# A change to a kernel

A Trainium2 kernel in raw Bass. Each change is traced through the code before it is run; then its result is given, and at the end why.

## The inputs

The reference program's inputs, by name, type and shape:

~~~text
L0_attn_x: float32 [8, 512, 128]
L0_attn_q_proj_weight: float32 [128, 128]
L0_attn_k_proj_weight: float32 [128, 128]
L0_attn_v_proj_weight: float32 [128, 128]
L0_attn_o_proj_weight: float32 [128, 128]
L0_ffn_router_w: float32 [64, 128]
L0_ffn_e_bias: float32 [64]
L0_ffn_Wg: float32 [64, 128, 64]
L0_ffn_Wu: float32 [64, 128, 64]
L0_ffn_Wd: float32 [64, 64, 128]
L0_ffn_SWg: float32 [128, 128]
L0_ffn_SWu: float32 [128, 128]
L0_ffn_SWd: float32 [128, 128]
~~~

## The kernel

This version passes the check below. Parts that the changes do not touch are left out, as marked.

~~~python
import math
from contextlib import ExitStack
import concourse.bass as bass
from concourse import mybir
# ... lines 5 to 11 stand in the diff
P = 128
B, S, D = 8, 512, 128
NH, C = 16, 8
NT = S // P
E, I = 64, 64
PAIRS = E * I // P
SHARED = 0
UNITS = PAIRS + 1
# ... lines 20 to 26 stand in the diff
HG = 4
GROUPS = NH // HG
RING = 8
STACK_PAIRS = NH // 2
# ... lines 31 to 39 stand in the diff
FOUND = 1.0e38
HEAD_COLS = 1280
KB_AT = (0, 512, 1024, 896)
ST_PARTS = ((0,), (1, 3), (2,))
# ... lines 44 to 51 stand in the diff
MOE_EVEN = dict(u=0.6, a=0.25, b=0.85, d=2.9, h=1.6)
MOE_ODD = dict(u=0.65, a=0.15, b=0.7, d=2.95, h=0.9, hi=1.9, lo=2.0)
FINISH = dict(fin=1.95, finT=2.45, ln=(2.45, 2.5, 2.75), finx=3.75)
# ... lines 55 to 74 stand in the diff
    coef_at = tail_at + tail["tk"] + tk_pace * TK_STEPS + tail["coefT"]
    out.append((coef_at, "coefT", 0))
    out += [(max(moe_place("h", UNITS + 2 * j - 3) - UNITS, coef_at) + 0.1, "c", j) for j in range(2)]
    return out
# ... lines 79 to 83 left out
STEADY = attention_places(*STEADY_ARGS, HEAD, GROUP, TAIL)
PACKED = {n: attention_places(*args, PACKED_HEAD, PACKED_GROUP, PACKED_TAIL) for n, args in enumerate(PACKED_ARGS)}
# ... lines 86 to 90 left out
def moe_places():
    out = []
    for u in range(UNITS):
# ... lines 94 to 96 left out
        if u != SHARED:
            out.append((moe_place("h", u), "h", u))
    for j in range(2, PAIRS // 2):
        out.append((moe_place("h", 2 * j - 2) + 0.05, "c", j))
# ... lines 101 to 103 left out
def order(first_step, last_step, batches):
    out = []
    for n in batches:
        for at, kind, i in STEADY:
            if first_step <= math.floor(n + max((at - BEYOND) / UNITS, -2)) <= last_step:
                out.append((n * UNITS + at, kind, n, i))
        if first_step <= n <= last_step:
            out += [(n * UNITS + at, kind, n, i) for at, kind, i in moe_places()]
    return [(kind, n, i) for _, kind, n, i in sorted(out, key=lambda x: x[0])]
def prologue_order():
    here = set(order(-2, -1, range(B)))
    out = [(at, kind, n, i) for n in PACKED for at, kind, i in PACKED[n] if (kind, n, i) in here]
    assert len(out) == len(here)
    out += [(at, "wld", 0, j) for j, at in enumerate(WEIGHT_LOADS)]
    out += [(at, "chunk", 0, j) for j, at in enumerate(WEIGHT_SPLITS)]
    return [(kind, n, i) for _, kind, n, i in sorted(out, key=lambda x: x[0])]
BANK_SM = ("q", "k", "v", "mx", "mT")
BANK_O = ("pv", "ot", "attT", "oproj", "x1T", "router", "coefT", "finT")
LN = ("oproj", "finT")
class Segment:
    def __init__(self, tasks):
        self.tasks = tasks
        self.numbers = {}
        for kinds in (BANK_SM, BANK_O, LN, ("q", "k")) + tuple((k,) for k in {t[0] for t in tasks}):
            here = [t for t in tasks if t[0] in kinds]
            self.numbers[kinds] = {t: n + 1 for n, t in enumerate(here)}
    def nth(self, kinds, task):
        return self.numbers.get(kinds, {}).get(task, 0)
    def last(self, kinds, task):
        here = [t for t in self.tasks[:self.tasks.index(task)] if t[0] in kinds]
        return here[-1] if here else None
    def total(self, kinds):
        return len(self.numbers.get(kinds, {}))
# ... lines 137 to 144 stand in the diff
        def sb(name, shape, dt=F32):
            return ctx.enter_context(nc.sbuf_tensor(name, shape, dt))
        def bank(name):
            return ctx.enter_context(nc.psum_tensor(name, [P, 512], F32))
        def sem(name):
            return ctx.enter_context(nc.semaphore(name))
# ... lines 151 to 154 left out
        sgu_hi, sgu_lo = sb("sgu_hi", [P, 2 * P], F32R), sb("sgu_lo", [P, 2 * P], F32R)
        sd_sb = sb("sd_sb", [P, D])
        wq_sb, wk_sb, wv_sb, wo_sb = (sb(f"w{n}_sb", [P, D]) for n in "qkvo")
# ... lines 158 to 177 stand in the diff
        att = sb("att", [P, NT, D])
        y = sb("y", [P, NT, D])
        stats = sb("stats", [P, NT, 6])
# ... lines 181 to 183 left out
        x1 = sb("x1", [P, 2, NT, D])
        x1T = sb("x1T", [P, S])
# ... lines 186 to 200 left out
        w_sum = sb("w_sum", [P, NT])
        x1_hi, x1_lo = sb("x1_hi", [P, 2, S], F32R), sb("x1_lo", [P, 2, S], F32R)
        hid = sb("hid", [P, 3, S])
# ... lines 204 to 210 stand in the diff
        x_in = sem("x_in")
        xtok_in = sem("xtok_in")
# ... lines 213 to 219 stand in the diff
        maxrows_in = [sem(f"maxrows_in{g}") for g in range(GROUPS)]
        st_full, exp_done = sem("st_full"), sem("exp_done")
        probs_ready = sem("probs_ready")
        var_done, rstd_done, x1_done = sem("var_done"), sem("rstd_done"), sem("x1_done")
        x1hi_done, coef_done = sem("x1hi_done"), sem("coef_done")
        coef_stored = sem("coef_stored")
        c_in = [sem(f"c_in{j}") for j in range(2)]
        g_full, u_full, d_full = sem("g_full"), sem("u_full"), sem("d_full")
        tanh_done, a_done, b_done = sem("tanh_done"), sem("a_done"), sem("b_done")
        h_done = sem("h_done")
        hidhi_done = sem("hidhi_done")
        low_done = sem("low_done")
        acc_free = sem("acc_free")
        out_ready, out_stored = sem("out_ready"), sem("out_stored")
        dve_step = sem("dve_step")
        wq_in, wkv_in = sem("wq_in"), sem("wkv_in")
        w_in = sem("w_in")
        id_in = sem("id_in")
        split_in = [sem(f"split_in{j}") for j in range(5)]
        hi_done = sem("hi_done")
        lo_done = sem("lo_done")
        waiting_free = sem("waiting_free")
        zero_done = sem("zero_done")
        const_done = sem("const_done")
        wide, narrow = E * I // 2, E * I // 4
        waiting = probs[:, :, :].rearrange("p h c -> p (h c)")
        coef_flat = coef_b[:, :, :, :].rearrange("p a j t -> p (a j t)")
        chunks = [(SWgu, sgu_hi[:, :], sgu_lo[:, :], hid[:, 0, 0:2 * P], 0),
                  (Wg[:, 0:wide], wg_hi[:, 0:wide], wg_lo[:, 0:wide], waiting[:, 0:wide], 1),
                  (Wu[:, 0:wide], wu_hi[:, 0:wide], wu_lo[:, 0:wide], waiting[:, wide:2 * wide], 2)]
        for src, hi, lo, parts in ((Wg, wg_hi, wg_lo, (2, 3)), (Wu, wu_hi, wu_lo, (2, 3)), (Wd, wd_hi, wd_lo, (0, 1))):
            for part in parts:
                cols, half = slice(part * narrow, (part + 1) * narrow), part % 2
                chunks.append((src[:, cols], hi[:, cols], lo[:, cols],
                               coef_flat[:, half * narrow:(half + 1) * narrow], 3 + half))
        assert len(chunks) == CHUNKS
        small = [(wo_sb, woT), (rw_sb, rwT), (bias_sb, bias.unsqueeze(0).to_broadcast([P, E])),
                 (sd_sb, SWd), (wd_sb, Wd[:, PAIRS // 2 * D:])]
        block = ctx.enter_context(nc.Block())
        def after(eng, seg, s, kinds, task, per=1):
            n = seg.nth(kinds, task)
            if n:
                eng.wait_ge(s, n * per)
        def bank_free(eng, seg, s, kinds, task, banks=1):
            n = seg.nth(kinds, task) - banks
            if n > 0:
# ... lines 266 to 271 stand in the diff
            return sum(t[0] == "rs" and t[2] % RING_PAIRS == j % RING_PAIRS and (t[1], t[2]) <= (n, j)
                       for t in seg.tasks)
        @block.sync
        def _(sp):
            sp.dma_start(wq_sb[:, :], wqT).then_inc(wq_in, 16)
# ... lines 277 to 283 stand in the diff
                    task = (kind, n, i)
                    par = n % 2
                    if kind == "wld":
                        place = chunks[i][4]
                        if i - 2 >= SPLIT_BY_DVE:
                            sp.wait_ge(lo_done, i - 2 - SPLIT_BY_DVE + 1)
                        sp.dma_start(chunks[i][3], chunks[i][0]).then_inc(split_in[place], 16)
                    if kind == "ld":
                        after(sp, seg, sm_full, BANK_SM, ("v", n - 1, 0))
                        sp.dma_start(xT_sb[:, :], xT[n]).then_inc(x_in, 16)
# ... lines 294 to 299 stand in the diff
                    if kind == "rs" and (n, i) == (0, 1):
                        for dst, src in small:
                            sp.dma_start(dst[:, :], src).then_inc(w_in, 16)
# ... lines 303 to 332 stand in the diff
                    if kind == "c":
                        after(sp, seg, coef_stored, ("coefT",), ("coefT", n, 0), 16)
                        before = ("h", n, 2 * i - 2) if i >= 2 else ("h", n - 1, UNITS - 3 + 2 * i)
                        after(sp, seg, h_done, ("h",), before)
# ... lines 337 to 344 stand in the diff
                pe.matmul(psum[:, :], hi, x1_hi[:, par, :], start=True, stop=False)
                pe.matmul(psum[:, :], hi, x1_lo[:, par, :], start=False, stop=False)
                return pe.matmul(psum[:, :], lo, x1_hi[:, par, :], start=False, stop=True)
            def tasks(seg):
                for kind, n, i in seg.tasks:
                    task = (kind, n, i)
                    par = n % 2
                    if kind in BANK_SM:
                        bank_free(pe, seg, sm_free, BANK_SM, task, banks=2)
                        sm = sm_of(seg, task)
                    if kind in BANK_O:
                        bank_free(pe, seg, ob_free, BANK_O, task)
# ... lines 357 to 360 left out
                    if kind == "pv" and (n, i) == (0, 0):
                        pe.wait_ge(w_in, 16 * len(small))
                    if kind == "mx" and (n, i) == (0, 0):
                        pe.wait_ge(const_done, CONSTS)
                        pe.wait_ge(zero_done, 2)
                    if kind in ("q", "k"):
                        after(pe, seg, x_in, ("ld",), ("ld", n, 0), 16)
                        w = wq_sb if kind == "q" else wk_sb
                        pe.matmul(sm[:, :], w[:, :], xT_sb[:, :], start=True, stop=True).then_inc(sm_full, 1)
                    if kind == "v":
                        for t in range(NT):
                            mm = pe.matmul(sm[:, t * P:(t + 1) * P], xT_sb[:, t * P:(t + 1) * P], wv_sb[:, :],
                                           start=True, stop=True)
                        mm.then_inc(sm_full, 1)
# ... lines 375 to 405 stand in the diff
                        for kb in range(NT):
                            wide = S - kb * P
                            for j in range(HG):
                                c0 = (HG * i + j) * VW
                                mm = pe.matmul(ob[32 * j:32 * j + 32, kb * P:S], v_sb[:, par, kb, c0:c0 + 32],
                                               probs[:, j, KB_AT[kb]:KB_AT[kb] + wide],
                                               start=(kb == 0), stop=(kb == NT - 1))
                        mm.then_inc(ob_full, 1)
                    if kind == "ot" or kind == "attT" or kind == "x1T" or kind == "finT":
                        if kind == "x1T":
                            after(pe, seg, x1_done, ("x1",), ("x1", n, 0))
                        if kind == "finT":
                            after(pe, seg, acc_free, ("fin",), ("fin", n, 0))
                        for t in range(NT):
                            src = {"ot": ev[:, t * P:(t + 1) * P], "attT": att[:, t, :],
                                   "x1T": x1[:, par, t, :], "finT": ev[:, t * P:(t + 1) * P]}[kind]
                            mm = pe.transpose(ob[:, t * P:(t + 1) * P], src, id_sb[:, :])
                        mm.then_inc(ob_full, 1)
                    if kind == "oproj" or kind == "router":
                        lhs, rhs, wide = (ev, wo_sb, D) if kind == "oproj" else (x1T, rw_sb, E)
                        for t in range(NT):
                            mm = pe.matmul(ob[:, t * wide:(t + 1) * wide], lhs[:, t * P:(t + 1) * P], rhs[:, :],
                                           start=True, stop=True)
                        mm.then_inc(ob_full, 1)
                    if kind == "coefT":
                        after(pe, seg, coef_done, ("coefT",), task)
                        for t in range(NT):
                            mm = pe.transpose(ob[0:E, t * P:(t + 1) * P], chosen[:, t, :], id_sb[:, :])
                        mm.then_inc(ob_full, 1)
                    if kind == "g":
# ... lines 436 to 439 left out
                        split_products(pg, hi, lo, par).then_inc(g_full, 1)
                    if kind == "u":
# ... lines 442 to 444 left out
                        split_products(pu, hi, lo, par).then_inc(u_full, 1)
                    if kind == "d":
                        if i == SHARED:
                            after(pe, seg, acc_free, ("fin",), ("fin", n - 1, 0))
                        first, last = i == 0, i == UNITS - 1
# ... lines 450 to 456 left out
                        else:
# ... lines 458 to 462 left out
                            pe.matmul(acc[:, :], w, hid[:, i % 3, :], start=first, stop=last).then_inc(d_full, 1)
            tasks(ALL)
        @block.scalar
        def _(act):
            def tasks(seg):
                for kind, n, i in seg.tasks:
                    task = (kind, n, i)
                    par = n % 2
                    if kind == "chunk":
                        _, hi, _, place, at = chunks[i]
                        act.wait_ge(split_in[at], 16 * sum(c[4] == at for c in chunks[:i + 1]))
                        act.activation(hi, place, ACT.Copy).then_inc(hi_done, 1)
                    if kind in ("q", "k"):
                        after(act, seg, sm_full, BANK_SM, task)
                        after(act, seg, parts_stored, ("q", "k"), ("k", n - 1, 0), 16 * PARTS)
                        act.activation(qk_parts[:, kind == "k", 0, :], sm_of(seg, task)[:, :], ACT.Copy)\
                            .then_inc(part1_done, 1)
                    if kind == "st":
                        h, part = divmod(i, 3)
                        after(act, seg, st_full, ("st",), task)
                        if (n, i) == (0, 0):
                            act.wait_ge(waiting_free, SPLIT_BY_DVE)
                        if part == 0 and h % HG == 0:
                            before = ("pv", n, h // HG - 1) if h else ("pv", n - 1, GROUPS - 1)
# ... lines 487 to 493 stand in the diff
                        act.activation(ev[:, :], ob[:, :], ACT.Copy).then_inc(ob_free, 1)
                    if kind == "x1T":
                        after(act, seg, ob_full, BANK_O, task)
# ... lines 497 to 499 left out
                        act.activation(x1_hi[:, par, :], ob[:, :], ACT.Copy).then_inc(x1hi_done, 1)
# ... lines 501 to 507 left out
                    if kind == "g":
                        after(act, seg, g_full, ("g",), task)
                        before = (n, i - 3) if i >= 3 else (n - 1, UNITS + i - 3)
                        if split_down(before[1]):
                            after(act, seg, low_done, ("lo",), ("lo", *before))
                        else:
                            after(act, seg, d_full, ("d",), ("d", *before))
                        act.activation(hid[:, i % 3, :], pg[:, :], ACT.Tanh, scale=0.5).then_inc(tanh_done, 1)
                    if kind == "hi":
                        after(act, seg, h_done, ("h",), ("h", n, i))
                        before = seg.last(("hi",), task)
                        if before:
                            after(act, seg, d_full, ("d",), ("d", *before[1:]))
                        act.activation(hid_hi[:, :], hid[:, i % 3, :], ACT.Copy).then_inc(hidhi_done, 1)
                    if kind == "fin":
                        after(act, seg, d_full, ("d",), ("d", n, UNITS - 1))
                        after(act, seg, ob_full, BANK_O, seg.last(("ot", "oproj", "finT"), task))
                        act.activation(ev[:, :], acc[:, :], ACT.Copy).then_inc(acc_free, 1)
# ... lines 526 to 536 stand in the diff
                    if kind == "chunk" and i >= SPLIT_BY_DVE:
# ... lines 538 to 556 stand in the diff
                        for diagonal in (blocks[:, 0:5:4, :], blocks[:, 7:9, :]):
                            ins = pool.affine_select(out=diagonal, in_=diagonal, compare_op=ALU.is_ge, fill=0.0,
                                                     base=0, pattern=[[0, 2], [1, P]], channel_multiplier=-1)
# ... lines 560 to 564 left out
                    if kind == "h":
                        after(pool, seg, b_done, ("b",), ("b", n, i))
                        half, j = divmod(i - 1, 2)
                        many = sum(t[0] == "c" and (t[1], t[2]) <= (n, half) and t[2] % 2 == half % 2
                                   for t in seg.tasks)
                        if many and seg.nth(("c",), ("c", n, half)):
                            pool.wait_ge(c_in[half % 2], 16 * many)
                        pool.tensor_tensor(hid[:, i % 3, :], hid[:, i % 3, :], coef_b[:, half % 2, j, :], ALU.mult)\
                            .then_inc(h_done, 1)
                    if kind == "lo":
                        after(pool, seg, hidhi_done, ("hi",), ("hi", n, i))
                        pool.tensor_tensor(hid_lo[:, :], hid[:, i % 3, :], hid_hi[:, :].bitcast(F32),
                                           ALU.subtract).then_inc(low_done, 1)
            tasks(ALL)
        @block.vector
        def _(dve):
            steps = [0]
            last_of = {}
            def done(ins, chain):
                steps[0] += 1
                ins.then_inc(dve_step, 1)
                last_of[chain] = steps[0]
# ... lines 587 to 593 stand in the diff
            def add_residual(seg, task, x_in):
                after(dve, seg, ob_full, BANK_O, task)
                dve.tensor_tensor(y[:, :, :].rearrange("p t d -> p (t d)"), ob[:, :],
                                  x_in.rearrange("p t d -> p (t d)"), ALU.add).then_inc(ob_free, 1)
            def norm_step(seg, i, task):
                if i == 0:
# ... lines 600 to 602 left out
                    done(last, "ln")
                elif i == 1:
                    ready("ln")
                    for t in range(NT):
                        last = dve.bn_aggr(mv[:, t, :], stats[:, t, :])
                    done(last, "ln")
                else:
                    ready("ln")
                    dve.tensor_scalar(var_eps[:, :], mv[:, :, 1], EPS, None, ALU.add).then_inc(var_done, 1)
            def normalise(seg, task, dst, s):
                after(dve, seg, rstd_done, LN, task)
                for t in range(NT):
                    last = dve.tensor_scalar(dst[:, t, :], y[:, t, :], mv[:, t, 0:1], rstd[:, t:t + 1],
                                             ALU.subtract, ALU.mult)
# ... lines 617 to 633 left out
            def routing_step(i):
# ... lines 635 to 637 left out
                elif i == 1:
                    last = dve.tensor_tensor(sfc[:, :].rearrange("p (t e) -> p t e", t=NT), th[:, :, :],
                                             bias_sb[:, :].unsqueeze(1).to_broadcast([P, NT, E]), ALU.add)
                elif i == 2:
                    dve.tensor_tensor(pair_hi[:, :], *pairs_of(sfc, NT * E), ALU.max)
                    last = dve.tensor_tensor(pair_lo[:, :], *pairs_of(sfc, NT * E), ALU.min)
# ... lines 644 to 651 left out
                elif i == 7:
                    last = dve.tensor_tensor(gs[:, :, 0:NG], pair_hi[:, 0:NT * NG].rearrange("p (t g) -> p t g", t=NT),
# ... lines 654 to 662 left out
                elif i == 12:
                    last = dve.tensor_tensor(sfc_groups, sfc_groups, g_mask[:, :, :].rearrange("p t g -> p (t g)")
# ... lines 665 to 670 left out
                elif i == 15:
                    last = dve.scalar_tensor_tensor(chosen[:, :, :], chosen[:, :, :], FOUND, th[:, :, :],
                                                    ALU.is_ge, ALU.mult)
                elif i == 16:
                    last = dve.reduce_sum(w_sum[:, :], chosen[:, :, :], AX_X)
                elif i == 17:
                    last = dve.tensor_scalar(w_sum[:, :], w_sum[:, :], 1e-20, None, ALU.add)
                elif i == 18:
                    last = dve.reciprocal(w_sum[:, :], w_sum[:, :])
                else:
                    dve.scalar_tensor_tensor(chosen[:, :, :], chosen[:, :, :], 0.5 * ROUTE_SCALE,
                                             w_sum[:, :].unsqueeze(2).to_broadcast([P, NT, E]),
                                             ALU.mult, ALU.mult).then_inc(coef_done, 1)
                    return
                done(last, "tk")
            def tasks(seg):
                steps[0] = 0
                last_of.clear()
                for kind, n, i in seg.tasks:
                    task = (kind, n, i)
                    par = n % 2
                    if kind == "chunk" and i < SPLIT_BY_DVE:
                        _, hi, lo, place, _ = chunks[i]
                        dve.wait_ge(hi_done, i + 1)
# ... lines 695 to 715 stand in the diff
                            ones = v_sb[:, half, :, 0:NH * VW].rearrange("p t (h e) -> p t h e", e=VW)[:, :, :, C]
                            last = dve.memset(ones, 1.0)
                        last.then_inc(const_done, 1)
                    if kind == "v":
                        after(dve, seg, sm_full, BANK_SM, task)
                        after(dve, seg, ob_full, BANK_O, ("pv", n - 2, GROUPS - 1))
                        dst = v_sb[:, par, :, 0:NH * VW].rearrange("p t (h e) -> p t h e", e=VW)[:, :, :, 0:C]
                        dve.tensor_copy(dst, sm_of(seg, task)[:, :].rearrange("p (t h c) -> p t h c", t=NT, c=C))\
                            .then_inc(sm_free, 1)
                    if kind == "mx":
                        h, part = divmod(i, 3)
                        after(dve, seg, sm_full, BANK_SM, task)
                        col = 0
                        for qb in MX_PARTS[part]:
                            wide = (qb + 1) * P
                            last = dve.tensor_tensor_reduce(
# ... lines 732 to 763 stand in the diff
                        o = ob[:, :].rearrange("p (t j e) -> p t j e", j=HG, e=32)
                        done(dve.reciprocal(rden[:, :, :], o[:, :, :, C]), "on")
                    if kind == "on":
                        ready("on")
                        o = ob[:, :].rearrange("p (t j e) -> p t j e", j=HG, e=32)
                        dst = att[:, :, i * HG * C:(i + 1) * HG * C].rearrange("p t (j c) -> p t j c", c=C)
# ... lines 770 to 776 stand in the diff
                    if kind == "x1":
                        normalise(seg, ("oproj", n, 0), x1[:, par], x1_done)
                    if kind == "x1T":
                        after(dve, seg, x1hi_done, ("x1T",), task)
                        dve.tensor_tensor(x1_lo[:, par, :], ob[:, :], x1_hi[:, par, :].bitcast(F32),
                                          ALU.subtract).then_inc(ob_free, 1)
                    if kind == "tk":
                        if i == 0:
                            after(dve, seg, ob_free, BANK_O, ("router", n, 0))
                        else:
                            ready("tk")
                        routing_step(i)
                    if kind == "a":
                        after(dve, seg, tanh_done, ("g",), ("g", n, i))
                        dve.scalar_tensor_tensor(hid[:, i % 3, :], hid[:, i % 3, :], 1.0, pg[:, :],
                                                 ALU.add, ALU.mult).then_inc(a_done, 1)
                    if kind == "b":
                        after(dve, seg, a_done, ("a",), ("a", n, i))
                        after(dve, seg, u_full, ("u",), ("u", n, i))
                        if i == SHARED:
                            ins = dve.scalar_tensor_tensor(hid[:, i % 3, :], hid[:, i % 3, :], 0.5, pu[:, :],
                                                           ALU.mult, ALU.mult)
                        else:
                            ins = dve.tensor_tensor(hid[:, i % 3, :], hid[:, i % 3, :], pu[:, :], ALU.mult)
                        ins.then_inc(b_done, 1)
# ... lines 802 to 808 stand in the diff
    import numpy as np
    import concourse.bacc as bacc
    from concourse.bass_utils import run_bass_kernel_spmd
    a = {k.removeprefix("L0_attn_").removeprefix("L0_ffn_"): np.asarray(v) for k, v in inputs.items()}
    quads = {k: a[k].reshape(E // 4, 2, 2, *a[k].shape[1:]) for k in ("Wg", "Wu", "Wd")}
    arrays = {
        "x": a["x"].reshape(B * S, D),
        "xT": a["x"].transpose(0, 2, 1),
        **{f"w{n}T": a[f"{n}_proj_weight"].reshape(NH, C, D).transpose(1, 0, 2).reshape(D, D).T for n in "qk"},
# ... lines 818 to 822 left out
        "SWgu": np.concatenate([a["SWg"], a["SWu"]], axis=1), "SWd": a["SWd"],
        "ident": np.eye(P, dtype=np.float32),
        "causal": np.where(np.arange(S)[None, :] > np.arange(P)[:, None] + S - P, -BIG, 0.0).astype(np.float32),
# ... lines 826 to 828 left out
    aps = {k: nc.dram_tensor(f"in_{k}", v.shape, mybir.dt.from_np(v.dtype), kind="ExternalInput").ap()
           for k, v in arrays.items()}
    out = nc.dram_tensor("out_0", (B * S, D), F32, kind="ExternalOutput").ap()
# ... lines 832 to 834 left out
~~~

## The check

Each version is built for the chip and then run in the instruction-level simulator with its race detector on. The run must end, and the outputs must be finite and agree with the reference within bounds. A version can fail by a data race, a semaphore race, a deadlock, NaN or inf, wrong values, a read of memory that it has not written, or a refusal by the build. The simulator fills memory that was never written with NaN and refuses most reads of bytes that still belong to an earlier tile.

## Change 1, to the kernel above

~~~diff
--- before.py
+++ after.py
@@ -5,7 +5,6 @@
 F32 = mybir.dt.float32
 F32R = mybir.dt.float32r
 BF16 = mybir.dt.bfloat16
-U32 = mybir.dt.uint32
 ALU = mybir.AluOpType
 ACT = mybir.ActivationFunctionType
 AX_X = mybir.AxisListType.X
@@ -20,7 +19,7 @@
 NG = 8
 GE = E // NG
 TK_STEPS = 20
-CONSTS = 5
+CONSTS = 3
 TOPG = 4
 ROUTE_SCALE = 2.5
 EPS = 1e-5
@@ -31,9 +30,10 @@
 RING_PAIRS = RING // 2
 SPLIT_BY_DVE = 3
 CHUNKS = 9
-PARTS = 3
+PARTS = 2
 QK_ROWS = PARTS * PARTS * C
-STACK = 96
+ROWS = QK_ROWS + PARTS
+TILE = 64
 VW = C + 1
 VPAD = NH * VW + 32 - VW
 BIG = 3.0e38
@@ -44,8 +44,8 @@
 MX_PARTS = ((0, 1), (2,), (3,))
 HEAD = dict(mx=(0.1, 0.43, 0.75), st=(0.15, 0.25, 0.7), mask=0.82)
 PACKED_HEAD = dict(mx=(0.1, 0.28, 0.75), st=(0.2, 0.2, 0.6), mask=0.92)
-GROUP = dict(mn=(-0.22, -0.15, 0.02, 0.14), mT=0.42, pv=0.05, ot=0.67, on=0.99)
-PACKED_GROUP = dict(mn=(-0.22, -0.2, -0.13, 0.19), mT=0.42, pv=0.1, ot=0.57, on=1.19)
+GROUP = dict(mn=(-0.22, 0.02), mT=0.42, pv=0.05, ot=0.67, on=0.99)
+PACKED_GROUP = dict(mn=(-0.2, 0.0), mT=0.42, pv=0.1, ot=0.57, on=1.19)
 TAIL = dict(attT=0.45, oproj=1.1, ln=(1.25, 1.25, 1.35), x1=2.25, x1T=3.15, router=4.15, tk=4.15, coefT=0.6)
 PACKED_TAIL = dict(attT=0.9, oproj=0.9, ln=(1.7, 1.7, 1.8), x1=2.7, x1T=3.7, router=4.15, tk=4.15,
                    coefT=0.8)
@@ -55,20 +55,22 @@
 def attention_places(max_at, st_at, pace, proj_at, stack_at, tail_at, tk_pace, head, group, tail):
     out = [(proj_at - 3.4, "ld", 0), (proj_at, "q", 0), (proj_at + 1, "k", 0), (proj_at + 2, "v", 0),
            (tail_at - 4, "ldtok", 0)]
-    for step in range(2):
-        out += [(proj_at + 0.5 + 0.4 * step, "qsplit", step), (proj_at + 1.5 + 0.4 * step, "ksplit", step)]
+    out += [(proj_at + 0.5, "qlo", 0), (proj_at + 1.5, "klo", 0)]
     for g in range(GROUPS):
         last = HG * (g + 1) * pace
         out += [(max_at + last + group["mT"] * pace, "mT", g)]
         out += [(st_at + last + group[kind] * pace, kind, g) for kind in ("pv", "ot", "on")]
-        out += [(max_at + last + off * pace, "mn", 4 * g + step) for step, off in enumerate(group["mn"])]
+        out += [(max_at + last + off * pace, "mn", 2 * g + step) for step, off in enumerate(group["mn"])]
     for j in range(STACK_PAIRS):
         at = stack_at[j] if j < RING_PAIRS else st_at + 2 * (j - RING_PAIRS + 1) * pace + stack_at[RING_PAIRS]
         out.append((at, "rs", j))
     for h in range(NH):
-        out += [(max_at + (h + off) * pace, "mx", 3 * h + part) for part, off in enumerate(head["mx"])]
-        out += [(st_at + (h + off) * pace, "st", 3 * h + part) for part, off in enumerate(head["st"])]
-        out.append((st_at + (h + head["mask"]) * pace, "mask", h))
+        first, second = h - h % 2, h % 2
+        out += [(max_at + (first + 2 * off) * pace + 1e-6 * (2 * part + second), "mx", 3 * h + part)
+                for part, off in enumerate(head["mx"])]
+        out += [(st_at + (first + 2 * off) * pace + 1e-6 * (2 * part + second), "st", 3 * h + part)
+                for part, off in enumerate(head["st"])]
+        out.append((st_at + (first + 2 * head["mask"] + 0.15 * second) * pace, "mask", h))
     out += [(tail_at + tail[kind], kind, 0) for kind in ("attT", "oproj", "x1", "x1T", "router")]
     out += [(tail_at + at, "ln", step) for step, at in enumerate(tail["ln"])]
     out += [(tail_at + tail["tk"] + tk_pace * step, "tk", step) for step in range(TK_STEPS)]
@@ -137,8 +139,8 @@
 def build(nc, x, xT, wqT, wkT, wvT, woT, rwT, bias, Wg, Wu, Wd, SWgu, SWd, ident, causal, out):
     x_tok = x.rearrange("(b t p) d -> b p t d", t=NT, p=P)
     out_tok = out.rearrange("(b t p) d -> b p t d", t=NT, p=P)
-    q_rows_dram = nc.dram_tensor("q_rows_dram", [2, PARTS, PARTS, C, NH, S], BF16).ap()
-    k_rows_dram = nc.dram_tensor("k_rows_dram", [2, PARTS, PARTS, C, NH, S], BF16).ap()
+    q_rows_dram = nc.dram_tensor("q_rows_dram", [2, PARTS, PARTS, C, NH, S], F32).ap()
+    k_rows_dram = nc.dram_tensor("k_rows_dram", [2, PARTS, PARTS, C, NH, S], F32).ap()
     coef_dram = nc.dram_tensor("coef_dram", [2, E, S], F32).ap()
     ALL = Segment(prologue_order() + order(0, B - 1, range(B)))
     with ExitStack() as ctx:
@@ -158,20 +160,17 @@
         rw_sb = sb("rw_sb", [P, E])
         bias_sb = sb("bias_sb", [P, E])
         id_sb = sb("id_sb", [P, P])
-        id_bf = sb("id_bf", [P, P], BF16)
         causal_sb = sb("causal_sb", [P, S], BF16)
         half_power = sb("half_power", [P, NT])
         xT_sb = sb("xT_sb", [P, S])
-        qk_parts = sb("qk_parts", [P, 2, PARTS, S], BF16)
-        rest = sb("rest", [P, S])
-        q_stack = sb("q_stack", [STACK, RING, S], BF16)
-        k_stack = sb("k_stack", [STACK, RING, S], BF16)
+        qk_parts = sb("qk_parts", [P, 2, PARTS, S], F32R)
+        q_stack = sb("q_stack", [P, RING_PAIRS, S], F32R)
+        k_stack = sb("k_stack", [P, RING_PAIRS, S], F32R)
         v_sb = sb("v_sb", [P, 2, NT, VPAD])
         max_out = sb("max_out", [P, 2, S], BF16)
-        row_max = sb("row_max", [P, 2, HG, NT])
-        max_rest = sb("max_rest", [P, HG * NT])
-        max_parts = sb("max_parts", [P, PARTS, HG * NT], BF16)
-        max_rows = sb("max_rows", [PARTS * HG * NT, P], BF16)
+        row_max = sb("row_max", [P, 2, 2, HG // 2, NT])
+        max_parts = sb("max_parts", [P, 2, PARTS, HG // 2 * NT])
+        max_rows = sb("max_rows", [PARTS * HG * NT, P], F32R)
         probs = sb("probs", [P, HG, HEAD_COLS])
         ev = sb("ev", [P, S])
         rden = sb("rden", [P, NT, HG])
@@ -204,7 +203,6 @@
         hid_hi, hid_lo = sb("hid_hi", [P, S], F32R), sb("hid_lo", [P, S], F32R)
         coef_b = sb("coef_b", [P, 2, 2, S])
         out_sb = sb("out_sb", [P, NT, D])
-        rows_at = sb("rows_at", [P, B * NT], U32)
         acc, pg, pu, ob = bank("acc"), bank("pg"), bank("pu"), bank("ob")
         sm_bank = bank("sm0"), bank("sm1")
         st_bank = bank("st0"), bank("st1")
@@ -213,7 +211,6 @@
         sm_full, sm_free = sem("sm_full"), sem("sm_free")
         ob_full, ob_free = sem("ob_full"), sem("ob_free")
         part1_done = sem("part1_done")
-        parts_done = sem("parts_done")
         parts_stored = sem("parts_stored")
         stacked = [sem(f"stacked{j}") for j in range(RING_PAIRS)]
         maxparts_done = sem("maxparts_done")
@@ -266,6 +263,8 @@
                 eng.wait_ge(s, n)
         def sm_of(seg, task):
             return sm_bank[seg.nth(BANK_SM, task) % 2]
+        def st_of(seg, task):
+            return st_bank[seg.nth(("st",), task) % 2]
         def group_nth(seg, kind, n, g):
             return sum(t[0] == kind and t[2] == g and t[1] <= n for t in seg.tasks)
         def ring_nth(seg, n, j):
@@ -277,7 +276,7 @@
             def store_part(kind, par, p):
                 dst = q_rows_dram[par, p] if kind == "q" else k_rows_dram[par, :, p]
                 sp.dma_start(dst.rearrange("o c h t -> (c h) o t"),
-                             qk_parts[:, kind == "k", p, :].unsqueeze(1).to_broadcast([P, PARTS, S]))\
+                             qk_parts[:, kind == "k", p, :].bitcast(F32).unsqueeze(1).to_broadcast([P, PARTS, S]))\
                     .then_inc(parts_stored, 16)
             def tasks(seg):
                 for kind, n, i in seg.tasks:
@@ -294,6 +293,10 @@
                         if n == 0:
                             sp.dma_start(wk_sb[:, :], wkT).then_inc(wkv_in, 16)
                             sp.dma_start(wv_sb[:, :], wvT).then_inc(wkv_in, 16)
+                    if kind == "ldtok":
+                        after(sp, seg, x1_done, ("x1",), seg.last(("x1",), task))
+                        after(sp, seg, out_ready, ("finx",), seg.last(("finx",), task))
+                        sp.dma_start(y[:, :, :], x_tok[n]).then_inc(xtok_in, 16)
                     if kind == "q" and n == 0:
                         sp.dma_start(id_sb[:, :], ident).then_inc(id_in, 16)
                         sp.dma_start(hid[:, 1, :], causal).then_inc(id_in, 16)
@@ -303,30 +306,32 @@
                     if kind in ("q", "k"):
                         for j in range(STACK_PAIRS - RING_PAIRS, STACK_PAIRS):
                             if seg.nth(("rs",), ("rs", n - 2, j)):
-                                sp.wait_ge(stacked[j % RING_PAIRS], 16 * 2 * ring_nth(seg, n - 2, j))
+                                sp.wait_ge(stacked[j % RING_PAIRS], 16 * 4 * ring_nth(seg, n - 2, j))
                         after(sp, seg, part1_done, ("q", "k"), task)
                         store_part(kind, par, 0)
-                    if kind in ("qsplit", "ksplit") and i == 1:
-                        after(sp, seg, parts_done, ("q", "k"), (kind[0], n, 0))
-                        for p in range(1, PARTS):
-                            store_part(kind[0], par, p)
+                    if kind in ("qlo", "klo"):
+                        after(sp, seg, sm_free, BANK_SM, (kind[0], n, 0))
+                        store_part(kind[0], par, 1)
                     if kind == "rs" and (n, i) == (0, 0):
                         sp.wait_ge(zero_done, 2)
-                        sp.wait_ge(const_done, 1)
                     if kind == "rs":
                         after(sp, seg, parts_stored, ("q", "k"), ("k", n, 0), 16 * PARTS)
                         before = (n, i - RING_PAIRS) if i >= RING_PAIRS else (n - 1, i + STACK_PAIRS - RING_PAIRS)
                         after(sp, seg, st_full, ("st",), ("st", before[0], 3 * 2 * (before[1] + 1) - 1))
-                        hs, j = slice(2 * i, 2 * i + 2), i % RING_PAIRS
-                        for stack, dram in ((q_stack, q_rows_dram), (k_stack, k_rows_dram)):
-                            sp.dma_start(stack[0:QK_ROWS, 2 * j:2 * j + 2, :],
-                                         dram[par, :, :, :, hs].rearrange("a b c h t -> (a b c) h t"))\
-                                .then_inc(stacked[j], 16)
+                        j = i % RING_PAIRS
+                        for half in range(2):
+                            for stack, dram in ((q_stack, q_rows_dram), (k_stack, k_rows_dram)):
+                                sp.dma_start(stack[TILE * half:TILE * half + QK_ROWS, j, :].bitcast(F32),
+                                             dram[par, :, :, :, 2 * i + half].rearrange("a b c t -> (a b c) t"))\
+                                    .then_inc(stacked[j], 16)
                     if kind == "mT":
                         after(sp, seg, sm_free, BANK_SM, (kind, n, i))
-                        dst = q_stack[QK_ROWS:QK_ROWS + PARTS, HG * i % RING:HG * i % RING + HG, :]
-                        sp.dma_start(dst.rearrange("p h (t q) -> p (h t) q", q=P), max_rows[:, :])\
-                            .then_inc(maxrows_in[i], 16)
+                        j = HG // 2 * i % RING_PAIRS
+                        for half in range(2):
+                            dst = q_stack[TILE * half + QK_ROWS:TILE * half + ROWS, j:j + HG // 2, :].bitcast(F32)
+                            many = PARTS * HG // 2 * NT
+                            sp.dma_start(dst.rearrange("p h (t q) -> p (h t) q", q=P),
+                                         max_rows[half * many:(half + 1) * many, :].bitcast(F32)).then_inc(maxrows_in[i], 16)
                     if kind == "coefT":
                         after(sp, seg, ob_free, BANK_O, task)
                         sp.dma_start(coef_dram[par], coef_T[:, :]).then_inc(coef_stored, 16)
@@ -337,8 +342,11 @@
                         src = coef_dram[par, 4 * i:4 * i + 4].rearrange("(e j) t -> e (j t)", e=2)
                         sp.dma_start(coef_b[:, i % 2, :, :].rearrange("p j t -> p (j t)"),
                                      src.unsqueeze(0).to_broadcast([I, 2, 2 * S])).then_inc(c_in[i % 2], 16)
+                    if kind == "finx":
+                        after(sp, seg, out_ready, ("finx",), (kind, n, i))
+                        sp.dma_start(out_tok[n], out_sb[:, :, :]).then_inc(out_stored, 16)
             tasks(ALL)
-            sp.wait_ge(out_stored, 16 * NT * B)
+            sp.wait_ge(out_stored, 16 * B)
         @block.tensor
         def _(pe):
             def split_products(psum, hi, lo, par):
@@ -375,31 +383,44 @@
                     if kind == "mx":
                         h, part = divmod(i, 3)
                         if i % (3 * 2) == 0 and seg.nth(("rs",), ("rs", n, h // 2)):
-                            pe.wait_ge(stacked[h // 2 % RING_PAIRS], 16 * 2 * ring_nth(seg, n, h // 2))
-                        col = 0
-                        for qb in MX_PARTS[part]:
-                            wide = (qb + 1) * P
-                            mm = pe.matmul(sm[:, col:col + wide], q_stack[0:QK_ROWS, h % RING, qb * P:(qb + 1) * P],
-                                           k_stack[0:QK_ROWS, h % RING, 0:wide], start=True, stop=True)
-                            col += wide
-                        mm.then_inc(sm_full, 1)
+                            pe.wait_ge(stacked[h // 2 % RING_PAIRS], 16 * 4 * ring_nth(seg, n, h // 2))
+                        if h % 2 == 0:
+                            other = ("mx", n, i + 3)
+                            bank_free(pe, seg, sm_free, BANK_SM, other, banks=2)
+                            col, j = 0, h // 2 % RING_PAIRS
+                            for qb in MX_PARTS[part]:
+                                wide = (qb + 1) * P
+                                for half, psum in enumerate((sm, sm_of(seg, other))):
+                                    at = TILE * half
+                                    mm = pe.matmul(psum[:, col:col + wide],
+                                                   q_stack[at:at + QK_ROWS, j, qb * P:(qb + 1) * P],
+                                                   k_stack[at:at + QK_ROWS, j, 0:wide], start=True, stop=True)
+                                    if qb == MX_PARTS[part][-1]:
+                                        mm.then_inc(sm_full, 1)
+                                col += wide
                     if kind == "mT":
                         after(pe, seg, maxparts_done, ("mT",), task)
-                        pe.transpose(sm[0:PARTS * HG * NT, 0:P // 2].bitcast(BF16),
-                                     max_parts[:, :, :].rearrange("p a b -> p (a b)"), id_bf[:, :])\
+                        pe.transpose(sm[0:PARTS * HG * NT, 0:P],
+                                     max_parts[:, :, :, :].rearrange("p a b c -> p (a b c)"), id_sb[:, :])\
                             .then_inc(sm_full, 1)
                     if kind == "st":
                         h, part = divmod(i, 3)
                         if i % (3 * HG) == 0 and seg.nth(("mT",), ("mT", n, h // HG)):
-                            pe.wait_ge(maxrows_in[h // HG], 16 * group_nth(seg, "mT", n, h // HG))
-                        bank_free(pe, seg, exp_done, ("st",), task, banks=2)
-                        col = 0
-                        for kb in ST_PARTS[part]:
-                            wide = S - kb * P
-                            mm = pe.matmul(st_bank[i % 2][:, col:col + wide], k_stack[:, h % RING, kb * P:(kb + 1) * P],
-                                           q_stack[:, h % RING, kb * P:S], start=True, stop=True)
-                            col += wide
-                        mm.then_inc(st_full, 1)
+                            pe.wait_ge(maxrows_in[h // HG], 16 * 2 * group_nth(seg, "mT", n, h // HG))
+                        if h % 2 == 0:
+                            other = ("st", n, i + 3)
+                            bank_free(pe, seg, exp_done, ("st",), other, banks=2)
+                            col, j = 0, h // 2 % RING_PAIRS
+                            for kb in ST_PARTS[part]:
+                                wide = S - kb * P
+                                for half, psum in enumerate((st_of(seg, task), st_of(seg, other))):
+                                    at = TILE * half
+                                    mm = pe.matmul(psum[:, col:col + wide],
+                                                   k_stack[at:at + ROWS, j, kb * P:(kb + 1) * P],
+                                                   q_stack[at:at + ROWS, j, kb * P:S], start=True, stop=True)
+                                    if kb == ST_PARTS[part][-1]:
+                                        mm.then_inc(st_full, 1)
+                                col += wide
                     if kind == "pv":
                         after(pe, seg, probs_ready, ("mask",), ("mask", n, HG * i + HG - 1))
                         after(pe, seg, sm_free, BANK_SM, ("v", n, 0))
@@ -487,7 +508,7 @@
                             after(act, seg, ob_full, BANK_O, before)
                         wide = sum(S - kb * P for kb in ST_PARTS[part])
                         at = KB_AT[ST_PARTS[part][0]]
-                        act.activation(probs[:, h % HG, at:at + wide], st_bank[i % 2][:, 0:wide], ACT.Exp,
+                        act.activation(probs[:, h % HG, at:at + wide], st_of(seg, task)[:, 0:wide], ACT.Exp,
                                        scale=C ** -0.5).then_inc(exp_done, 1)
                     if kind in ("pv", "attT"):
                         after(act, seg, ob_full, BANK_O, task)
@@ -526,11 +547,11 @@
             tasks(ALL)
         @block.gpsimd
         def _(pool):
-            pool.memset(k_stack[64:STACK, :, :], 1.0).then_inc(zero_done, 1)
+            for half in range(2):
+                ones = pool.memset(k_stack[TILE * half + QK_ROWS:TILE * half + ROWS, :, :].bitcast(F32), 1.0)
+            ones.then_inc(zero_done, 1)
             pool.wait_ge(zero_done, 1)
             pool.memset(v_sb[:, :, :, :], 0.0).then_inc(zero_done, 1)
-            pool.iota(rows_at[:, :], [[P, B * NT]], base=0, channel_multiplier=1).then_inc(zero_done, 1)
-            pool.wait_ge(zero_done, 3)
             def tasks(seg):
                 for kind, n, i in seg.tasks:
                     task = (kind, n, i)
@@ -538,19 +559,6 @@
                         _, hi, lo, place, _ = chunks[i]
                         pool.wait_ge(hi_done, i + 1)
                         pool.tensor_tensor(lo, place, hi.bitcast(F32), ALU.subtract).then_inc(lo_done, 1)
-                    if kind == "ldtok":
-                        after(pool, seg, x1_done, ("x1",), seg.last(("x1",), task))
-                        after(pool, seg, out_ready, ("finx",), seg.last(("finx",), task))
-                        for t in range(NT):
-                            at = bass.IndirectOffsetOnAxis(ap=rows_at[:, n * NT + t:n * NT + t + 1], axis=0)
-                            pool.indirect_dma_start(out=y[:, t, :], out_offset=None, in_=x, in_offset=at)\
-                                .then_inc(xtok_in, 16)
-                    if kind == "finx":
-                        after(pool, seg, out_ready, ("finx",), task)
-                        for t in range(NT):
-                            at = bass.IndirectOffsetOnAxis(ap=rows_at[:, n * NT + t:n * NT + t + 1], axis=0)
-                            pool.indirect_dma_start(out=out, out_offset=at, in_=out_sb[:, t, :], in_offset=None)\
-                                .then_inc(out_stored, 16)
                     if kind == "mask":
                         after(pool, seg, exp_done, ("st",), ("st", n, 3 * i + 2))
                         blocks = probs[:, i % HG, :].rearrange("p (a b) -> p a b", b=P)
@@ -587,7 +595,6 @@
             def ready(chain):
                 if chain in last_of:
                     dve.wait_ge(dve_step, last_of[chain])
-            dve.memset(q_stack[64:STACK, :, :], 0.0).then_inc(const_done, 1)
             dve.memset(half_power[:, :], -0.5).then_inc(const_done, 1)
             dve.memset(gs[:, :, NG:NG + TOPG], -BIG)
             dve.memset(g_keep[:, :, TOPG:8], -BIG)
@@ -695,21 +702,11 @@
                         dve.tensor_tensor(lo, place, hi.bitcast(F32), ALU.subtract).then_inc(waiting_free, 1)
                     if kind in ("q", "k"):
                         after(dve, seg, part1_done, ("q", "k"), task)
-                        bank_free(dve, seg, parts_done, ("q", "k"), task)
-                        dve.tensor_tensor(rest[:, :], sm_of(seg, task)[:, :], qk_parts[:, kind == "k", 0, :],
+                        parts = qk_parts[:, kind == "k"]
+                        dve.tensor_tensor(parts[:, 1, :], sm_of(seg, task)[:, :], parts[:, 0, :].bitcast(F32),
                                           ALU.subtract).then_inc(sm_free, 1)
-                    if kind in ("qsplit", "ksplit"):
-                        parts = qk_parts[:, kind == "ksplit"]
-                        if i == 0:
-                            after(dve, seg, sm_free, BANK_SM, (kind[0], n, 0))
-                            done(dve.tensor_copy(parts[:, 1, :], rest[:, :]), kind)
-                        else:
-                            ready(kind)
-                            dve.tensor_tensor(parts[:, 2, :], rest[:, :], parts[:, 1, :], ALU.subtract)\
-                                .then_inc(parts_done, 1)
                     if kind == "v" and n == 0:
                         dve.wait_ge(id_in, 32)
-                        dve.tensor_copy(id_bf[:, :], id_sb[:, :]).then_inc(const_done, 1)
                         dve.tensor_copy(causal_sb[:, :], hid[:, 1, :]).then_inc(const_done, 1)
                         dve.wait_ge(zero_done, 2)
                         for half in range(2):
@@ -732,32 +729,26 @@
                                 out=max_out[:, seg.nth(BANK_SM, task) % 2, col:col + wide],
                                 in0=sm_of(seg, task)[:, col:col + wide], in1=causal_sb[:, S - wide:S],
                                 scale=1.0, scalar=-BIG, op0=ALU.add, op1=ALU.max,
-                                accum_out=row_max[:, h // HG % 2, h % HG, qb:qb + 1])
+                                accum_out=row_max[:, h // HG % 2, h % 2, h % HG // 2, qb:qb + 1])
                             col += wide
                         last.then_inc(sm_free, 1)
                     if kind == "mn":
-                        g, step = divmod(i, 4)
-                        rm = row_max[:, g % 2, :, :].rearrange("p h t -> p (h t)")
+                        g, step = divmod(i, 2)
+                        rm = row_max[:, g % 2, :, :, :].rearrange("p a h t -> p a (h t)")
                         if step == 0:
                             after(dve, seg, sm_free, BANK_SM, ("mx", n, 3 * (HG * g + HG) - 1))
-                            done(dve.tensor_scalar(max_parts[:, 0, :], rm, -1.0, None, ALU.mult), "mn")
-                        elif step == 1:
-                            ready("mn")
-                            done(dve.scalar_tensor_tensor(max_rest[:, :], rm, -1.0, max_parts[:, 0, :],
-                                                          ALU.mult, ALU.subtract), "mn")
-                        elif step == 2:
-                            ready("mn")
-                            done(dve.tensor_copy(max_parts[:, 1, :], max_rest[:, :]), "mn")
+                            done(dve.tensor_scalar(max_parts[:, :, 0, :].bitcast(F32R), rm, -1.0, None, ALU.mult),
+                                 "mn")
                         else:
                             ready("mn")
-                            dve.tensor_tensor(max_parts[:, 2, :], max_rest[:, :], max_parts[:, 1, :],
-                                              ALU.subtract).then_inc(maxparts_done, 1)
+                            dve.scalar_tensor_tensor(max_parts[:, :, 1, :], rm, -1.0, max_parts[:, :, 0, :],
+                                                     ALU.mult, ALU.subtract).then_inc(maxparts_done, 1)
                     if kind == "mT":
                         after(dve, seg, sm_full, BANK_SM, task)
                         before = ("mT", n, i - 1) if i else ("mT", n - 1, GROUPS - 1)
                         if seg.nth(("mT",), before):
-                            dve.wait_ge(maxrows_in[before[2]], 16 * group_nth(seg, *before))
-                        dve.tensor_copy(max_rows[:, :], sm_of(seg, task)[0:PARTS * HG * NT, 0:P // 2].bitcast(BF16))\
+                            dve.wait_ge(maxrows_in[before[2]], 16 * 2 * group_nth(seg, *before))
+                        dve.tensor_copy(max_rows[:, :], sm_of(seg, task)[0:PARTS * HG * NT, 0:P])\
                             .then_inc(sm_free, 1)
                     if kind == "ot":
                         after(dve, seg, ob_full, BANK_O, task)
@@ -770,7 +761,7 @@
                         dve.tensor_tensor(dst, o[:, :, :, 0:C], rden[:, :, :].unsqueeze(3)
                                           .to_broadcast([P, NT, HG, C]), ALU.mult).then_inc(ob_free, 1)
                     if kind == "oproj":
-                        after(dve, seg, xtok_in, ("ldtok",), ("ldtok", n, 0), 16 * NT)
+                        after(dve, seg, xtok_in, ("ldtok",), ("ldtok", n, 0), 16)
                         add_residual(seg, task, y[:, :, :])
                     if kind == "ln":
                         norm_step(seg, i % 3, ("oproj" if i < 3 else "finT", n, 0))
@@ -802,7 +793,7 @@
                     if kind == "finT":
                         add_residual(seg, task, x1[:, par])
                     if kind == "finx":
-                        after(dve, seg, out_stored, ("finx",), ("finx", n - 1, 0), 16 * NT)
+                        after(dve, seg, out_stored, ("finx",), ("finx", n - 1, 0), 16)
                         normalise(seg, ("finT", n, 0), out_sb, out_ready)
             tasks(ALL)
 def kernel(**inputs):
~~~

### Trace

1. The diff in order.
 - U32 goes; CONSTS 5→3; PARTS 3→2; STACK is replaced by ROWS and TILE.
 - `mn` has two steps; `mx`/`st` places run by head pairs; qsplit/ksplit become qlo/klo.
 - DRAM rows become F32. qk_parts, q_stack, k_stack and max_rows become F32R; row_max and max_parts get new shapes. id_bf, rest, max_rest, rows_at and parts_done go.
 - SP takes over ldtok and finx; rs issues four DMAs, mT two.
 - PE issues `mx` and `st` for two heads at partitions 0 and 64.
 - ACT uses `st_of`; Pool has new memsets and no indirect DMAs.
 - DVE has new splits, maxima and out_stored/xtok_in counts.

2. Shapes. QK_ROWS = 2·2·8 = 32 and ROWS = 34, so the halves occupy partitions 0–33 and 64–97. Per partition q_stack is 4·512·4 = 8192 bytes, as 8·512·2 was. qk_parts grows 6144→8192, while `rest` gives back 2048. Other changes are a few hundred bytes.

3. Constant counts. The increments left on const_done are half_power, causal_sb and the last `ones` memset: three, equal to CONSTS. zero_done receives one from the second k_stack memset and one from v_sb: two, as PE, SP and DVE wait. Could the first k_stack memset be unordered, lacking its own increment? Partitions 32–33 belong to Pool core 2 and 96–97 to core 6. The Trainium skill's GPSIMD page says an instruction completes only when all eight cores signal, and each core serves instructions in turn; the second completion therefore covers the first. PE also waits `pe.wait_ge(zero_done, 2)` before its first `mx`.

4. Unwritten rows. The removed zero memset of q_stack covered spare rows under a 96-row contraction. Now `mx` reads at:at+32 and `st` reads at:at+34. Rows 0–31 come from rs, k rows 32–33 from the memset, q rows 32–33 from the mT DMA. Every row read has a writer.

5. Projection split. ACT writes part 0, rounded to F32R; DVE writes `parts[:, 1, :]` as PSUM minus part 0 and increments sm_free. SP stores part 0 after part1_done and part 1 at qlo after sm_free. That is 32 on parts_stored per q or k. Can part 1 be overwritten early? DVE waits part1_done, and ACT had waited parts_stored for `("k", n - 1, 0)` at 16·PARTS; closed. All uses of parts_done go with the semaphore.

6. Rows in DRAM. For q, part p fills `[par, p, :]`; for k, `[par, :, p]`. Rows (a,b,c) thus multiply q part a by k part b: all four products. rs takes head 2i+half into 32 partitions at 64·half, slot i%4. The F32 bitcasts on both DMA sides mean no cast, which SP's hardware path would not allow.

7. stacked: four DMAs add 64 per rs. PE and SP both wait `16 * 4 * ring_nth`. The slot's next rs waits st_full for i = 6b+5, which is head 2b+1, part 2, the pair's last `st`. For j=4 the previous pair's last `st` lies at 1.4 pace, earlier than the former 1.7.

8. `mx` pair, n=0, h=0, part 0. Tasks i=0 and i=3 have places differing by 1e-6, so their BANK_SM numbers are adjacent, say k and k+1, hence different banks. PE waits sm_free ≥ k−1 for the other. That depends only on earlier DVE tasks. Does the first increment come before the bank is complete? qb=0 writes both banks at 0:128; qb=1 writes 128:384 and increments on each. Each increment follows its bank's last matmul, and the PE completes matmuls in order. The odd task only repeats satisfied waits. For h=14, part 2, the width is 512, one bank; the same counting holds. A mid trip with mT at 4.42 falls between parts, shifting parity without separating a pair.

9. Bank conflict between row tiles: the skill's PSUM page warns that two row tiles may not write one bank at once. Half 0 writes only `sm`, half 1 only `sm_of(other)`; reuse of either waits on sm_free. The concern closes.

10. `st` pair. `st_of` uses nth(("st",))%2, so neighbours alternate between st0 and st1. For task k PE waits exp_done ≥ k−1, implying both banks are drained. ACT reads by the same function. The old `i % 2` would not match the new order, but no use of it remains. Widths: 512, 384+128 = 512, 256. A mask at 1.64/1.79 follows part 2 at 1.4; the group's last mask at 3.79 precedes pv at 4.05 (packed 3.99 against 4.1). probs reuse: head 4g+4, part 0 comes first at 4.3 and waits the previous pv; head 4g+5 follows it on ACT.

11. Maxima. row_max is indexed (g%2, h%2, h%4//2, qb). The last `mx` of a group lies at 3.5, mn step 0 at 3.78 (packed 3.8), step 1 at 4.02 (4.0), mT at 4.42. Step 0 rounds the high part; step 1 waits `ready("mn")` and forms the remainder. Transposing [128, 32] gives 32 rows ordered (half, part, pair, t), fp32 into fp32 PSUM with id_sb. id_sb was loaded before the DVE constants that PE awaited. Does mn overwrite max_parts under the transpose? Next mn step 0 waits sm_free of a later `mx` on the same in-order PE, so no.

12. mT DMAs. Rows 0–15 are half 0: two parts × two pairs × four t, written as (p, h t, q) into slots 2g%4 and the next. This matches row_max. 32 counts per mT; `st` and the DVE max_rows overwrite wait `16 * 2`. The previous `st` reads of that slot ended before its rs, which precedes the group's `mx`, which precedes mT.

13. Token and output DMAs. ldtok waits the preceding x1 and finx, then one DMA adds 16 on xtok_in; oproj waits 16 per ldtok. finx stores after its own out_ready and adds 16; the next normalise waits for the previous store, and the final wait is 16·B. All these point to earlier places in the common order, except SP's finx, which pairs with DVE's own finx. No cycle appears.

14. Operand legality. Partition starts of the compute operands are 0, 32, 64 and 96, matmul outputs one bank, Pool touches only SBUF. A two-part F32R split with all four products should keep about the precision of three bf16 parts; x1's split uses F32R likewise. F32R under 32- and 64-row tiles, and F32-typed writers of F32R buffers, are points on which the Trainium skill does not say; no printed line refuses them.

15. Forecast: no failing count, row or bank was found. The riskiest new access is the early write of the odd head's bank by PE, closed by `bank_free(pe, seg, sm_free, BANK_SM, other, banks=2)` together with the adjacent places. The version should pass; the remaining doubt is a builder rule on F32R.

Verdict before the run: it passes the check (chance of passing: 82 in 100).

### Result

The version passed the check. It also gave the right result on a Trainium2 chip.

## Why change 1 passed

A near version deadlocked:

~~~text
DeadlockException: Deadlock detected!
simulate(): machine quiescent with 41 timeline(s) still parked — deadlock:
  core 0 I-110: parked on SemWait { wait: SyncWait { sync_type: semaphore, id: 117, ant_name: Some("st_full"), wait_mode: sem_ge_imm, wait_value: Some(6), wait_reg: None }, receive_overhead_ns: 0 }
  core 0 I-11124: parked on SemWait { wait: SyncWait { sync_type: semaphore, id: 102, ant_name: Some("sm_full"), wait_mode: sem_ge_imm, wait_value: Some(21), wait_reg: None }, receive_overhead_ns: 7 }
[cut]
~~~

From that version to this one:

~~~diff
--- before.py
+++ after.py
@@ -67,7 +67,7 @@
     for h in range(NH):
         first, second = h - h % 2, h % 2
-        out += [(max_at + (first + 2 * off) * pace + 1e-6 * second, "mx", 3 * h + part)
+        out += [(max_at + (first + 2 * off) * pace + 1e-6 * (2 * part + second), "mx", 3 * h + part)
                 for part, off in enumerate(head["mx"])]
-        out += [(st_at + (first + 2 * off) * pace + 1e-6 * second, "st", 3 * h + part)
+        out += [(st_at + (first + 2 * off) * pace + 1e-6 * (2 * part + second), "st", 3 * h + part)
                 for part, off in enumerate(head["st"])]
         out.append((st_at + (first + 2 * head["mask"] + 0.15 * second) * pace, "mask", h))
~~~

The rule comes from the code. At an even head, PE also issues the odd head's matmuls and waits `bank_free(pe, seg, exp_done, ("st",), other, banks=2)`. This can be met only if `other` comes directly after the task in the `st` numbering.

The weak place is `PACKED_HEAD`, `st=(0.2, 0.2, 0.6)`, where parts 0 and 1 tie. The passing offset, `1e-6 * (2 * part + second)`, sorts the tie as i = 0, 3, 1, 4. For i=0, `other` (i=3) is number 2, so nothing is awaited, and `st_of` gives the two heads different banks.

With `1e-6 * second` the stable sort gives 0, 1, 3, 4. Then i=3 is number 3. PE would wait for `exp_done` to reach 1 before issuing i=0, but ACT makes that first increment only after i=0's own matmuls. Numbers 1 and 3 would also share a bank.

The message fits: likely SP's `rs` j=4 is parked on `st_full` 6, which is i=5 of batch 0, and likely a DVE task on `sm_full` 21. The PE entry is not among the printed lines. `mx` has no tied offsets. The chip run shows the passing version correct; the near version on a chip is not run.

The trace in hindsight. The forecast was right. Steps 8 and 10 decided it: step 8 tested adjacency for `mx` using the 1e-6 offset. Step 10 relied on it for `st` without testing the packed tie (0.2, 0.2), the one place where it could break.

Step 3 is false in "Partitions 32–33 belong to Pool core 2 and 96–97 to core 6": cores count from the operand's start partition, so core 0 writes both pairs. Its conclusion stands.

Step 14's precision claim and F32R legality were guesses. The pass settles both for this check, and the chip run gave the right result.

To carry over. When one engine starts issuing a second task's work early and waits by that task's place in a sorted list, check every placement table for equal offsets: a tie can put another task between the pair and turn the wait into a wait on itself.
